# A change to a kernel

A Trainium2 kernel in raw Bass. Each change is traced through the code before it is run; then its result is given, and at the end why.

## The inputs

From the reference program:

~~~python
kernel_name = 'mk_gnn_ffn_d2_gnn_r8_ddf2d8'
~~~

The reference program's inputs, by name, type and shape:

~~~text
x: float32 [1250, 512]
src: int32 [21250]
dst: int32 [21250]
L0_gnn_Wl0: float32 [512, 512]
L0_gnn_bl0: float32 [512]
L0_gnn_Wr0: float32 [512, 512]
L0_gnn_Wl1: float32 [512, 512]
L0_gnn_bl1: float32 [512]
L0_gnn_Wr1: float32 [512, 512]
L0_ffn_w_q: float32 [512, 512]
L0_ffn_keys: float32 [8, 256, 2, 32]
L0_ffn_weight_down_embed: float32 [8192, 512]
L0_ffn_weight_up_embed: float32 [8192, 512]
L1_gnn_W1: float32 [512, 512]
L1_gnn_b1: float32 [512]
L1_gnn_W2: float32 [512, 512]
L1_gnn_b2: float32 [512]
L1_ffn_r_w1: float32 [512, 128]
L1_ffn_r_b1: float32 [128]
L1_ffn_r_w2: float32 [128, 3]
L1_ffn_r_b2: float32 [3]
L1_ffn_wq0: float32 [512, 512]
L1_ffn_wk0: float32 [512, 512]
L1_ffn_wv0: float32 [512, 512]
L1_ffn_wo0: float32 [512, 512]
L1_ffn_wq1: float32 [512, 512]
L1_ffn_wk1: float32 [512, 256]
L1_ffn_wv1: float32 [512, 256]
L1_ffn_wo1: float32 [512, 512]
L1_ffn_wq2: float32 [512, 512]
L1_ffn_wk2: float32 [512, 64]
L1_ffn_wv2: float32 [512, 64]
L1_ffn_wo2: float32 [512, 512]
~~~

## The kernel

This version passes the check below. Parts that the changes do not touch are left out, as marked.

~~~python
from contextlib import ExitStack
import concourse.bass as bass
from concourse import mybir
FP32 = mybir.dt.float32
BF16 = mybir.dt.bfloat16
FP16 = mybir.dt.float16
I32 = mybir.dt.int32
U32 = mybir.dt.uint32
ALU = mybir.AluOpType
ACT = mybir.ActivationFunctionType
X = mybir.AxisListType.X
NODES, D = 1250, 512
ROWS = 125
TILES = NODES // ROWS
FC = D // 128
EDGES = 21250
EROWS = 125
PER = 5
GROUPS = EDGES // (EROWS * PER)
WIN = 46
SLOTS = TILES + 1
WINDOWS = -(-NODES // WIN)
ADJ_W = NODES + WIN
OH_W = NODES + 3
HEADS, DKEY, KEYS, TOPK = 8, 32, 256, 16
GRID = TOPK * TOPK
DHEAD = 64
LN_EPS = 1e-5
BN_SCALE = float(1.0 / (1.0 + 1e-5) ** 0.5)
REPLACED = -3.0e38
TAKEN = -1.0e38
FREE = 1
GELU_A, GELU_C = 0.044715, 0.7978845608028654
KV_OPTS = (8, 4, 1)
SC = [(0, 512), (512, 1024), (1024, NODES)]
TB = [(0, 4), (4, 8), (8, TILES)]
def build(nc, a, out):
    ctx = ExitStack()
    with ctx:
        def sb(name, shape, dt=FP32):
            return ctx.enter_context(nc.sbuf_tensor(name, shape, dt))
        def sem(name):
            return ctx.enter_context(nc.semaphore(name))
        ds = bass.ds
# ... lines 45 to 47 left out
        xs = sb("xs", [128, TILES, D])
        wA = sb("wA", [128, FC, D])
        wB = sb("wB", [128, FC, D])
        wC = sb("wC", [128, FC, D])
        wD = sb("wD", [128, FC, D])
        wdT = sb("wdT", [128, FC, GRID])
        wu = sb("wu", [128, 2, D])
        sim = sb("sim", [128, HEADS, KEYS])
        grid = sb("grid", [128, HEADS, GRID])
        left = sb("left", [128, HEADS, GRID])
        row = sb("row", [128, D])
        colA = sb("colA", [128, FC, ROWS])
        colB = sb("colB", [128, FC, ROWS])
# ... lines 61 to 93 left out
        nmax = sb("nmax", [128, HEADS])
        psum_p = sb("psum_p", [128, HEADS])
        rinv = sb("rinv", [128, HEADS])
        ps = ctx.enter_context(nc.psum_tensor("ps", [128, 8, 512], FP32))
        xsf = xs[:, :, :].rearrange("p t n -> p (t n)")
        EG = EROWS * PER
# ... lines 100 to 119 left out
        def words(t):
            return t[:, :, :].rearrange("p a b -> p (a b)")
# ... lines 122 to 126 left out
        adjf = adj[:, :, :].rearrange("p a b -> p (a b)")
        vals = adjf[:, 0:TILES * D].rearrange("p (t n) -> p t n", n=D)
        probs = [adjf[0:ROWS, 5120 + 1250 * i:6370 + 1250 * i] for i in range(2)]
        probT = [adjf[0:ROWS, 7620 + 1250 * i:8870 + 1250 * i].rearrange("p (t n) -> p t n", n=ROWS) for i in range(2)]
        attn = adjf[0:ROWS, 10120:10632]
        outs = adjf[0:ROWS, 10632:11144]
        regAf = regA[:, :, :].rearrange("p t n -> p (t n)")
        keyT = regAf[:, 0:FC * NODES].rearrange("p (c n) -> p c n", n=NODES)
        x4T = regBf[:, 0:FC * NODES].rearrange("p (c n) -> p c n", n=NODES)
        rw1 = wdT[:, :, 0:128]
        def cols(bank):
            return ps[:, bank, 0:FC * ROWS].rearrange("p (c n) -> p c n", n=ROWS)
        psAgg, psTr, psQ = cols(0), cols(1), cols(3)
        psOut = ps[0:ROWS, 2, :]
# ... lines 141 to 146 left out
        def psS(i, c):
            return ps[0:ROWS, 3 * i + c, 0:SC[c][1] - SC[c][0]]
        def psSall(i):
            return ps[0:ROWS, 3 * i:3 * i + 3, :].rearrange("p a b -> p (a b)")[:, 0:NODES]
        psPT = ps[0:ROWS, 6, :]
        psPV = ps[0:ROWS, 7, :]
# ... lines 153 to 224 left out
        n_aggT = sem("n_aggT")
# ... lines 226 to 228 left out
        x3_done = sem("x3_done")
# ... lines 230 to 232 left out
        x4_tr = sem("x4_tr")
        x4_trT = sem("x4_trT")
# ... lines 235 to 242 left out
        kv_arrived = sem("kv_arrived")
        kv_ready = sem("kv_ready")
        qo_arrived = sem("qo_arrived")
        qo_ready = sem("qo_ready")
        k_cols = sem("k_cols")
        k_k = sem("k_k")
        k_kS = sem("k_kS")
        k_v = sem("k_v")
        k_vS = sem("k_vS")
        a_cols = sem("a_cols")
        a_q = sem("a_q")
        a_qT = sem("a_qT")
        a_s = sem("a_s")
        a_max = sem("a_max")
        a_exp = sem("a_exp")
        a_pt = sem("a_pt")
        a_ptS = sem("a_ptS")
        a_ptS2 = sem("a_ptS2")
        a_pv = sem("a_pv")
        a_dve = sem("a_dve")
        a_norm = sem("a_norm")
        a_otr = sem("a_otr")
        a_oT = sem("a_oT")
        a_o = sem("a_o")
        a_out = sem("a_out")
        stored = sem("stored")
        out_free = sem("out_free")
        FREED = (
# ... lines 271 to 273 left out
            n_aggT, x3_done, x4_tr, x4_trT, k_kS, k_v, k_vS, a_pt, a_ptS, a_ptS2,
            a_exp, a_o, a_out, out_free)
        block = ctx.enter_context(nc.Block())
        def w_view(ap):
            return ap.rearrange("(f p) n -> p f n", p=128)
        @block.sync
        def _(sp):
            sp.dma_start(src_i, a["src"].rearrange("(g e) -> g e", e=EG)).then_inc(edges_in, 16)
            sp.dma_start(dst_i, a["dst"].rearrange("(g e) -> g e", e=EG)).then_inc(edges_in, 16)
            sp.dma_start(regA[0:ROWS, :, :], a["x"].rearrange("(t p) n -> p t n", p=ROWS)).then_inc(x_in, 16)
            for freed in FREED:
                sp.sem_inc(freed, FREE)
            sp.dma_start(wA[:, :, :], w_view(a["Wl0T"])).then_inc(sage0_in, 16)
            sp.dma_start(wB[:, :, :], w_view(a["Wr0T"])).then_inc(sage0_in, 16)
            for i, n in enumerate(("bl0", "bl1", "b2")):
                sp.dma_start(biases[32 * i:32 * i + 1, :], a[n].rearrange("(o n) -> o n", o=1)).then_inc(bias_in, 16)
            sp.dma_start(wC[:, :, :], w_view(a["Wl1T"])).then_inc(sage1_in, 16)
            sp.dma_start(wD[:, :, :], w_view(a["Wr1T"])).then_inc(sage1_in, 16)
            sp.dma_start(wdT[:, :, :], w_view(a["wdT"][:, 0:GRID])).then_inc(expert_in, 16)
            sp.dma_start(wu[:, :, :], a["wu"][0:GRID, :].rearrange("(e p) n -> p e n", p=128)).then_inc(expert_in, 16)
            sp.dma_start(b1c[:, :], a["b1c"]).then_inc(b1_in, 16)
            sp.dma_start(rb1[:, :], a["rb1"].rearrange("(p o) -> p o", o=1)).then_inc(b1_in, 16)
            sp.dma_start(rw2[:, :], a["rw2"]).then_inc(b1_in, 16)
            sp.dma_start(rb2[:, :], a["rb2"].rearrange("(o n) -> o n", o=1)).then_inc(b1_in, 16)
            sp.wait_ge(s0_dense, TILES + FREE)
            sp.dma_start(wA[:, :, :], w_view(a["wq"])).then_inc(peer_in, 16)
            sp.wait_ge(keys_zero, 1)
            for h in range(HEADS):
                b = h % 4
                sp.dma_start(keyb[32 * b:32 * b + 32, h // 4, KEYS * b:KEYS * b + KEYS],
                             a["keysT"][0, h]).then_inc(peer_in, 16)
            with sp.Fori(0, TILES) as t:
                sp.wait_ge(x1_norm, t + FREE)
                sp.dma_start(xres[0:ROWS, :], a["x"].rearrange("(t p) n -> p t n", p=ROWS)[:, ds(t, 1), :]
                             ).then_inc(x_again, 16)
            sp.wait_ge(s1_dense, TILES + FREE)
            sp.dma_start(wC[:, :, :], w_view(a["W1"])).then_inc(gin_in, 16)
            sp.dma_start(wD[:, :, :], w_view(a["W2"])).then_inc(gin_in, 16)
            sp.wait_ge(f_hid, TILES + FREE)
            sp.dma_start(rw1, w_view(a["rw1"])).then_inc(router_in, 16)
            sp.wait_ge(r_sel, 1)
            sel = sp.value_load(seli[0:1, 0:1], min_val=0, max_val=2)
            for i, n_kv in enumerate(KV_OPTS):
                reps = HEADS // n_kv
                with sp.If(sel == i):
                    for w, n in ((wA, "wk"), (wB, "wv")):
                        for f in range(FC):
                            for r in range(reps):
                                dst = w[:, f, :].rearrange("p (k r d) -> p k r d", r=reps, d=DHEAD)[:, :, r, :]
                                sp.dma_start(dst, w_view(a[f"{n}{i}"])[:, f, :].rearrange("p (k d) -> p k d", d=DHEAD)
                                             ).then_inc(kv_arrived, 16)
                    sp.wait_ge(n_dense, TILES)
                    sp.dma_start(wC[:, :, :], w_view(a[f"wq{i}"])).then_inc(qo_arrived, 16)
                    sp.dma_start(wD[:, :, :], w_view(a[f"wo{i}"])).then_inc(qo_arrived, 16)
                    sp.wait_ge(kv_arrived, 16 * 2 * reps * FC)
            sp.sem_inc(kv_ready, 1)
            sp.wait_ge(qo_arrived, 32)
            sp.sem_inc(qo_ready, 1)
            with sp.Fori(0, TILES) as t:
                sp.wait_ge(a_out, t + 1 + FREE)
                sp.dma_start(out.rearrange("(t p) n -> p t n", p=ROWS)[:, ds(t, 1), :], outs).then_inc(stored, 16)
                sp.wait_ge(stored, 16 * t + 16)
                sp.sem_inc(out_free, 1)
            sp.wait_ge(stored, 16 * TILES)
        @block.gpsimd
        def _(g):
            nc.gpsimd.memset(ident[:, :], 0.0).then_inc(consts_set, 1)
            nc.gpsimd.memset(nhalf[:, :], -0.5).then_inc(consts_set, 1)
            nc.gpsimd.memset(ones_b[:, :], 1.0).then_inc(consts_set, 1)
            nc.gpsimd.memset(ones_r[:, :], 1.0).then_inc(consts_set, 1)
            g.wait_ge(consts_set, 4)
            nc.gpsimd.affine_select(out=ident[:, :], in_=ident[:, :], compare_op=ALU.not_equal, fill=1.0, base=0,
# ... lines 346 to 348 left out
            nc.gpsimd.iota(iota_w, pattern=[[1, WIN]], base=0, channel_multiplier=0,
                           allow_small_or_imprecise_dtypes=True).then_inc(iotas_set, 1)
            nc.gpsimd.memset(adjf, 0.0).then_inc(adj_zero, 1)
            def inv_std(n, dve_sem, dve_at, sem_out, b):
                g.wait_ge(dve_sem, dve_at)
                g.nop(nofuse=True)
                nc.gpsimd.tensor_scalar(rstd[0:ROWS, b:b + 1], mv[0:ROWS, b, 1:2], LN_EPS, None, ALU.add
                                        ).then_inc(sem_out, 1)
                g.wait_ge(sem_out, n + 1)
                nc.gpsimd.tensor_tensor(rstd[0:ROWS, b:b + 1], rstd[0:ROWS, b:b + 1], nhalf[0:ROWS, 0:1], ALU.pow
                                        ).then_inc(sem_out, 1)
# ... lines 360 to 413 left out
            def coefficients(t):
                g.wait_ge(b_pS, t + 1 + FREE)
                g.wait_ge(g_done, t + 1 + FREE)
                nc.gpsimd.tensor_tensor(coef[:, :], coef[:, :], gelu[:, :], ALU.mult).then_inc(b_coef, 1)
            def residual2(t):
                g.wait_ge(b_upS, t + 1 + FREE)
                nc.gpsimd.tensor_tensor(xs[0:ROWS, ds(t, 1), :], xs[0:ROWS, ds(t, 1), :], ups[0:ROWS, :].unsqueeze(1),
                                        ALU.add).then_inc(x2_done, 1)
# ... lines 422 to 452 left out
            with g.Fori(0, TILES) as t:
                g.wait_ge(x4_trT, TILES + FREE)
                g.wait_ge(k_v, t + FREE)
                g.nop(nofuse=True)
                nc.gpsimd.tensor_copy(colB[:, :, :], x4T[:, :, ds(t * ROWS, ROWS)]).then_inc(k_cols, 1)
            g.wait_ge(k_v, TILES + FREE)
            with g.Fori(0, TILES) as t:
                g.wait_ge(a_o, t + FREE)
                g.nop(nofuse=True)
                nc.gpsimd.tensor_copy(colB[:, :, :], x4T[:, :, ds(t * ROWS, ROWS)]).then_inc(a_cols, 1)
        @block.scalar
        def _(act):
            with act.Fori(0, TILES) as t:
                act.wait_ge(s0_tr, t + 1 + FREE)
                act.wait_ge(s0_dense, t + FREE)
                nc.scalar.copy(colB[:, :, :], psTr).then_inc(s0_trT, 1)
                act.wait_ge(s0_dense, t + 1 + FREE)
                nc.scalar.activation(regB[0:ROWS, ds(t, 1), :], psOut.unsqueeze(1), ACT.Relu).then_inc(s0_out, 1)
            def rows_T(t):
                act.wait_ge(s1_tr, t + 1)
                act.wait_ge(f_q, t + FREE)
                nc.scalar.copy(colB[:, :, :], psTr).then_inc(s1_trT, 1)
            def front(t):
                act.wait_ge(f_tr, t + 1 + FREE)
# ... lines 477 to 528 left out
            def x4_T(t):
                act.wait_ge(x4_tr, t + 1 + FREE)
                nc.scalar.copy(x4T[:, :, ds(t * ROWS, ROWS)], psTr).then_inc(x4_trT, 1)
# ... lines 532 to 544 left out
            act.wait_ge(r_hid, 1)
            nc.scalar.activation(hidr[:, :], psE[:, 0:1], ACT.Relu, bias=rb1[:, 0:1]).then_inc(r_hidS, 1)
            act.wait_ge(r_dve, 2)
            nc.scalar.activation(rt[0:1, 8:11], rt[0:1, 0:3], ACT.Exp, bias=rt[0:1, 4:5],
                                 accum_out=rt[0:1, 12:13]).then_inc(r_exp, 1)
            with act.Fori(0, TILES) as t:
                act.wait_ge(k_k, t + 1)
                nc.scalar.copy(keyT[:, :, ds(t * ROWS, ROWS)], psQ).then_inc(k_kS, 1)
            with act.Fori(0, TILES) as t:
                act.wait_ge(a_q, t + 1)
                nc.scalar.mul(colA[:, :, :], cols(6), DHEAD ** -0.5).then_inc(a_qT, 1)
                for h in range(HEADS):
                    if h >= 1:
                        act.wait_ge(a_pt, 3 * HEADS * t + 3 * h + FREE)
                        nc.scalar.copy(probT[(h - 1) % 2][:, 8:10, :],
                                       psPT[:, 0:2 * ROWS].rearrange("p (t n) -> p t n", n=ROWS)).then_inc(a_ptS2, 1)
                    act.wait_ge(a_max, HEADS * t + h + 1)
                    nc.scalar.activation(probs[h % 2], psSall(h % 2), ACT.Exp, bias=nmax[0:ROWS, h:h + 1],
                                         accum_out=psum_p[0:ROWS, h:h + 1]).then_inc(a_exp, 1)
                act.wait_ge(a_pt, 3 * HEADS * (t + 1) + FREE)
                nc.scalar.copy(probT[(HEADS - 1) % 2][:, 8:10, :],
                               psPT[:, 0:2 * ROWS].rearrange("p (t n) -> p t n", n=ROWS)).then_inc(a_ptS2, 1)
                act.wait_ge(a_otr, t + 1)
                nc.scalar.copy(colB[:, :, :], cols(6)).then_inc(a_oT, 1)
        @block.vector
        def _(v):
# ... lines 571 to 575 left out
            v.wait_ge(edge_dve, 3)
            nc.vector.tensor_scalar(rel_f, dst_f, bm[:, 0:1], None, ALU.subtract).then_inc(edge_dve, 1)
            v.wait_ge(edge_dve, 4)
            nc.vector.tensor_reduce(bm[:, 1:2], rel_f, X, ALU.max).then_inc(edge_dve, 1)
            v.wait_ge(edge_cols, 1)
            nc.vector.tensor_copy(src_c.rearrange("p g j -> p j g"),
# ... lines 582 to 674 left out
            def mean_T2(t):
                v.wait_ge(f_hid, t + FREE)
                mean_T(t, s1_agg, s1_dense, s1_aggT)
# ... lines 678 to 799 left out
            v.wait_ge(r_dve, 1)
            nc.vector.tensor_reduce(rt[0:1, 4:5], rt[0:1, 0:3], X, ALU.max, negate=True).then_inc(r_dve, 1)
            v.wait_ge(r_exp, 1)
            nc.vector.reciprocal(rt[0:1, 13:14], rt[0:1, 12:13]).then_inc(r_dve, 1)
            v.wait_ge(r_dve, 3)
            nc.vector.tensor_scalar(rt[0:1, 16:19], rt[0:1, 8:11], rt[0:1, 13:14], None, ALU.mult).then_inc(r_dve, 1)
            v.wait_ge(r_dve, 4)
            nc.vector.tensor_reduce(rt[0:1, 20:21], rt[0:1, 16:19], X, ALU.max).then_inc(r_dve, 1)
            v.wait_ge(r_dve, 5)
            nc.vector.tensor_scalar(rt[0:1, 24:27], rt[0:1, 16:19], rt[0:1, 20:21], None, ALU.is_lt).then_inc(r_dve, 1)
            v.wait_ge(r_dve, 6)
            nc.vector.tensor_scalar(rt[0:1, 28:29], rt[0:1, 25:26], 1.0, None, ALU.add).then_inc(r_dve, 1)
            v.wait_ge(r_dve, 7)
            nc.vector.tensor_tensor(seli[0:1, 0:1], rt[0:1, 28:29], rt[0:1, 24:25], ALU.mult).then_inc(r_sel, 1)
            with v.Fori(0, TILES) as t:
                v.wait_ge(k_v, t + 1 + FREE)
                nc.vector.tensor_copy(vals[0:ROWS, ds(t, 1), :], psOut.unsqueeze(1)).then_inc(k_vS, 1)
            def probs_T(t, h, c):
                lo, hi = TB[c]
                v.wait_ge(a_pt, 3 * HEADS * t + 3 * h + c + 1 + FREE)
                nc.vector.tensor_copy(probT[h % 2][:, lo:hi, :],
                                      psPT[:, 0:(hi - lo) * ROWS].rearrange("p (t n) -> p t n", n=ROWS)
                                      ).then_inc(a_ptS, 1)
            with v.Fori(0, TILES) as t:
                for h in range(HEADS):
                    if h >= 1:
                        probs_T(t, h - 1, 0)
                        probs_T(t, h - 1, 1)
                    v.wait_ge(a_s, HEADS * t + h + 1)
                    v.wait_ge(a_exp, HEADS * t + FREE)
                    nc.vector.tensor_reduce(nmax[0:ROWS, h:h + 1], psSall(h % 2), X, ALU.max, negate=True
                                            ).then_inc(a_max, 1)
                probs_T(t, HEADS - 1, 0)
                probs_T(t, HEADS - 1, 1)
                v.wait_ge(a_exp, HEADS * t + HEADS + FREE)
                nc.vector.reciprocal(rinv[0:ROWS, :], psum_p[0:ROWS, :]).then_inc(a_dve, 1)
                v.wait_ge(a_dve, t + 1)
                v.wait_ge(a_pv, HEADS * (t + 1))
                nc.vector.tensor_tensor(attn.rearrange("p (h d) -> p h d", d=DHEAD), psPV.rearrange("p (h d) -> p h d", d=DHEAD),
                                        rinv[0:ROWS, :].unsqueeze(2).broadcast_to([ROWS, HEADS, DHEAD]),
                                        ALU.mult).then_inc(a_norm, 1)
                v.wait_ge(a_o, t + 1 + FREE)
                v.wait_ge(out_free, t + FREE)
                nc.vector.tensor_tensor(outs.unsqueeze(1), ps[0:ROWS, 7, :].unsqueeze(1), xs[0:ROWS, ds(t, 1), :], ALU.add
                                        ).then_inc(a_out, 1)
        @block.tensor
        def _(pe):
# ... lines 847 to 855 left out
            tr(psE[0:1, 2 * PER * GROUPS:(2 * PER + 1) * GROUPS], bm[:, 0:1], idg)
            tr(psE[0:1, (2 * PER + 1) * GROUPS:(2 * PER + 2) * GROUPS], bm[:, 1:2], idg).then_inc(edge_cols, 1)
            def count(b, ohs):
                for t in range(TILES):
# ... lines 860 to 885 left out
            def transpose4(o, x):
                for f in range(FC):
                    last = tr(o[:, f, :], x[:, 128 * f:128 * f + 128], idr)
                return last
            def to_rows(o, lhs, w, start=True, stop=True):
                for f in range(FC):
                    last = mm(o, lhs[:, f, :], w[:, f, :], start=start and f == 0, stop=stop and f == FC - 1)
                return last
            def to_cols(o, w, rhs):
                for c in range(o.shape[1]):
                    for f in range(FC):
                        last = mm(o[:, c, :], w[:, f, 128 * c:128 * c + 128], rhs[:, f, :],
                                  start=f == 0, stop=f == FC - 1)
                return last
            def bias(o, i, stop):
                return mm(o, ones_r[32 * i:32 * i + 1, :], biases[32 * i:32 * i + 1, :], start=False, stop=stop)
# ... lines 902 to 970 left out
            def gin(t):
                pe.wait_ge(n_aggT, t + FREE)
                aggregate(t, regA).then_inc(n_agg, 1)
# ... lines 974 to 1000 left out
            pe.wait_ge(r_hidS, 1)
            mm(psE[0:1, 4:7], hidr[:, :], rw2[:, :], start=True, stop=True).then_inc(r_logit, 1)
            pe.wait_ge(kv_ready, 1)
            with pe.Fori(0, TILES) as t:
                pe.wait_ge(k_cols, t + 1)
                pe.wait_ge(k_kS, t + FREE)
                to_cols(psQ, wA, colB).then_inc(k_k, 1)
                pe.wait_ge(k_vS, t + FREE)
                to_rows(psOut, colB, wB).then_inc(k_v, 1)
            pe.wait_ge(qo_ready, 1)
            pe.wait_ge(k_kS, TILES + FREE)
            pe.wait_ge(k_vS, TILES + FREE)
            def score(t, h, c):
                r = slice(64 * (h % 2), 64 * (h % 2) + 64)
                if c == 0 and h >= 2:
                    pe.wait_ge(a_exp, HEADS * t + h - 1 + FREE)
                last = mm(psS(h % 2, c), colA[r, h // 2, :], keyT[r, h // 2, SC[c][0]:SC[c][1]], start=True, stop=True)
                if c == 2:
                    last.then_inc(a_s, 1)
            def prob_tr(t, h, c):
                lo, hi = TB[c]
                pe.wait_ge(a_exp, HEADS * t + h + 1 + FREE)
                if c == 0:
                    pe.wait_ge(a_ptS2, HEADS * t + h + FREE)
                else:
                    pe.wait_ge(a_ptS, 2 * HEADS * t + 2 * h + c + FREE)
                for k in range(lo, hi):
                    last = tr(psPT[:, ROWS * (k - lo):ROWS * (k - lo + 1)], probs[h % 2][:, ROWS * k:ROWS * (k + 1)], idr)
                last.then_inc(a_pt, 1)
            def prob_v(t, h):
                pe.wait_ge(a_ptS, 2 * HEADS * t + 2 * h + 2 + FREE)
                pe.wait_ge(a_ptS2, HEADS * t + h + 1 + FREE)
                for k in range(TILES):
                    last = mm(psPV[:, DHEAD * h:DHEAD * (h + 1)], probT[h % 2][:, k, :],
                              vals[0:ROWS, k, DHEAD * h:DHEAD * (h + 1)], start=k == 0, stop=k == TILES - 1)
                last.then_inc(a_pv, 1)
            with pe.Fori(0, TILES) as t:
                pe.wait_ge(a_cols, t + 1)
                pe.wait_ge(a_out, t + FREE)
                to_cols(cols(6), wC, colB).then_inc(a_q, 1)
                pe.wait_ge(a_qT, t + 1)
                for c in range(3):
                    score(t, 0, c)
                for h in range(HEADS):
                    for c in range(3):
                        if h + 1 < HEADS:
                            score(t, h + 1, c)
                        prob_tr(t, h, c)
                    if h >= 1:
                        prob_v(t, h - 1)
                prob_v(t, HEADS - 1)
                pe.wait_ge(a_norm, t + 1)
                transpose4(cols(6), attn).then_inc(a_otr, 1)
                pe.wait_ge(a_oT, t + 1)
                to_rows(ps[0:ROWS, 7, :], colB, wD).then_inc(a_o, 1)
def kernel(x, src, dst, L0_gnn_Wl0, L0_gnn_bl0, L0_gnn_Wr0, L0_gnn_Wl1, L0_gnn_bl1, L0_gnn_Wr1, L0_ffn_w_q,
# ... lines 1057 to 1073 left out
    for name, value in given.items():
        v = np.ascontiguousarray(value)
        arrays[f"in_{name}"] = v
        aps[name] = nc.dram_tensor(f"in_{name}", v.shape, mybir.dt.from_np(v.dtype), kind="ExternalInput").ap()
    out = nc.dram_tensor("out_x", (NODES, D), FP32, kind="ExternalOutput").ap()
# ... lines 1079 to 1082 left out
~~~

## The check

Each version is built for the chip and then run in the instruction-level simulator with its race detector on. The run must end, and the outputs must be finite and agree with the reference within bounds. A version can fail by a data race, a semaphore race, a deadlock, NaN or inf, wrong values, a read of memory that it has not written, or a refusal by the build. The simulator fills memory that was never written with NaN and refuses most reads of bytes that still belong to an earlier tile.

## Change 1, to the kernel above

~~~diff
--- before.py
+++ after.py
@@ -32,7 +32,8 @@
 FREE = 1
 GELU_A, GELU_C = 0.044715, 0.7978845608028654
 KV_OPTS = (8, 4, 1)
-SC = [(0, 512), (512, 1024), (1024, NODES)]
+SC = [[(0, 512), (512, 1024), (1024, NODES)], [(286, 798), (798, NODES), (0, 286)]]
+OWN = [(0, 1024), (286, NODES)]
 TB = [(0, 4), (4, 8), (8, TILES)]
 def build(nc, a, out):
     ctx = ExitStack()
@@ -52,9 +53,10 @@
         wD = sb("wD", [128, FC, D])
         wdT = sb("wdT", [128, FC, GRID])
         wu = sb("wu", [128, 2, D])
-        sim = sb("sim", [128, HEADS, KEYS])
-        grid = sb("grid", [128, HEADS, GRID])
-        left = sb("left", [128, HEADS, GRID])
+        work = sb("work", [128, 3, HEADS, KEYS])
+        sim = work[:, 0, :, :]
+        grid = work[:, 1, :, :]
+        left = work[:, 2, :, :]
         row = sb("row", [128, D])
         colA = sb("colA", [128, FC, ROWS])
         colB = sb("colB", [128, FC, ROWS])
@@ -92,7 +94,8 @@
         basei = sb("basei", [1, GROUPS], I32)
         flagi = sb("flagi", [1, 2], I32)
         nmax = sb("nmax", [128, HEADS])
-        psum_p = sb("psum_p", [128, HEADS])
+        psum_p = sb("psum_p", [128, 2, HEADS])
+        psums = sb("psums", [128, HEADS])
         rinv = sb("rinv", [128, HEADS])
         ps = ctx.enter_context(nc.psum_tensor("ps", [128, 8, 512], FP32))
         xsf = xs[:, :, :].rearrange("p t n -> p (t n)")
@@ -118,20 +121,25 @@
             "p (b j w) -> p b j w", b=2, j=PER)
         iota_n = regBf[0:EROWS, 3500:3500 + 640].bitcast(FP16)[:, 0:OH_W]
         def words(t):
-            return t[:, :, :].rearrange("p a b -> p (a b)")
+            return t.rearrange("p a b -> p (a b)")
         oh_src = [[oh_src0[:, j, :] for j in range(PER)],
                   [words((sim, sim, grid, grid, left)[j])[0:EROWS, 640 * (j % 2):640 * (j % 2) + 640].bitcast(BF16)[:, 0:OH_W]
                    for j in range(PER)]]
         rdeg = adj[:, TILES, 0:NODES]
         keyb = wB[:, :, :].rearrange("p a b -> p (a b)").rearrange("p (c n) -> p c n", c=2)
         adjf = adj[:, :, :].rearrange("p a b -> p (a b)")
-        vals = adjf[:, 0:TILES * D].rearrange("p (t n) -> p t n", n=D)
-        probs = [adjf[0:ROWS, 5120 + 1250 * i:6370 + 1250 * i] for i in range(2)]
-        probT = [adjf[0:ROWS, 7620 + 1250 * i:8870 + 1250 * i].rearrange("p (t n) -> p t n", n=ROWS) for i in range(2)]
-        attn = adjf[0:ROWS, 10120:10632]
-        outs = adjf[0:ROWS, 10632:11144]
+        key_h = adjf[:, 0:5000].bitcast(FP16).rearrange("p (h n) -> p h n", n=NODES)
+        key_l = adjf[:, 5000:10000].bitcast(FP16).rearrange("p (h n) -> p h n", n=NODES)
+        probs = [adjf[0:ROWS, 10000 + 1250 * i:11250 + 1250 * i] for i in range(2)]
+        cross = adjf[:, 10000:12500].bitcast(FP16).rearrange("p (c n) -> p c n", n=NODES)
+        attn = adjf[0:ROWS, 12500:13012]
+        outs = adjf[0:ROWS, 13012:13524]
+        vals = work[:, :, :, :].rearrange("p a b c -> p (a b c)")[0:ROWS, 0:TILES * D].bitcast(FP16).rearrange(
+            "p (t s n) -> p t s n", s=2, n=D)
+        probT = [w[0:ROWS, :, :].rearrange("p a b -> p (a b)")[:, 0:1250].bitcast(FP16).rearrange(
+            "p (s t n) -> p s t n", s=2, n=ROWS) for w in (wA, wB)]
         regAf = regA[:, :, :].rearrange("p t n -> p (t n)")
-        keyT = regAf[:, 0:FC * NODES].rearrange("p (c n) -> p c n", n=NODES)
+        query = regAf[:, 0:5000].bitcast(FP16).rearrange("p (h n) -> p h n", n=NODES)
         x4T = regBf[:, 0:FC * NODES].rearrange("p (c n) -> p c n", n=NODES)
         rw1 = wdT[:, :, 0:128]
         def cols(bank):
@@ -144,11 +152,10 @@
         psUp = ps[0:ROWS, 7, :]
         psAdj = [ps[:, i, 0:SLOTS * WIN].rearrange("p (s w) -> p s w", w=WIN) for i in range(2)]
         psE = ps[:, 2, :]
-        def psS(i, c):
-            return ps[0:ROWS, 3 * i + c, 0:SC[c][1] - SC[c][0]]
-        def psSall(i):
-            return ps[0:ROWS, 3 * i:3 * i + 3, :].rearrange("p a b -> p (a b)")[:, 0:NODES]
-        psPT = ps[0:ROWS, 6, :]
+        psf = ps[0:ROWS, :, :].rearrange("p a b -> p (a b)")
+        def psScore(i):
+            return psf[:, NODES * i:NODES * (i + 1)]
+        psTP = [ps[0:ROWS, 5 + i, :] for i in range(2)]
         psPV = ps[0:ROWS, 7, :]
         x_in = sem("x_in")
         edges_in = sem("edges_in")
@@ -246,34 +253,64 @@
         qo_ready = sem("qo_ready")
         k_cols = sem("k_cols")
         k_k = sem("k_k")
-        k_kS = sem("k_kS")
+        k_high = sem("k_high")
+        k_low = sem("k_low")
+        k_q = sem("k_q")
+        q_high = sem("q_high")
+        q_low = sem("q_low")
         k_v = sem("k_v")
-        k_vS = sem("k_vS")
-        a_cols = sem("a_cols")
-        a_q = sem("a_q")
-        a_qT = sem("a_qT")
-        a_s = sem("a_s")
+        v_high = sem("v_high")
+        v_low = sem("v_low")
+        crossed = sem("crossed")
+        a_score = sem("a_score")
         a_max = sem("a_max")
         a_exp = sem("a_exp")
-        a_pt = sem("a_pt")
-        a_ptS = sem("a_ptS")
-        a_ptS2 = sem("a_ptS2")
+        a_tr = sem("a_tr")
+        tr_act = sem("tr_act")
+        tr_dve = sem("tr_dve")
         a_pv = sem("a_pv")
-        a_dve = sem("a_dve")
+        a_inv = sem("a_inv")
         a_norm = sem("a_norm")
-        a_otr = sem("a_otr")
-        a_oT = sem("a_oT")
-        a_o = sem("a_o")
-        a_out = sem("a_out")
         stored = sem("stored")
         out_free = sem("out_free")
         FREED = (
             adj_added, s0_aggT, s0_tr, s0_trT, s0_dense, s0_out, s1_aggT, s1_dense,
             x1_norm, f_tr, f_trT, f_q, f_qT, f_simS, f_hid, f_hidT, p_top, p_grid,
             p_exp, p_weight, p_diag, b_p, b_pS, b_up, b_upS, g_done, x2_done,
-            n_aggT, x3_done, x4_tr, x4_trT, k_kS, k_v, k_vS, a_pt, a_ptS, a_ptS2,
-            a_exp, a_o, a_out, out_free)
+            n_aggT, x3_done, x4_tr, x4_trT, k_high, k_low, q_high, q_low, k_v, v_high, v_low,
+            tr_dve, out_free)
         block = ctx.enter_context(nc.Block())
+        def turns(t, h):
+            out_ = ["probs"] * 3 if (h >= 2 or not first(t)) and (not last_(t) or h < 2) else []
+            if not first(t) and h == 3:
+                out_ = out_ + ["attnT"]
+            if not first(t) and h == 4:
+                out_ = out_ + ["out"]
+            return out_
+        def first(t):
+            return isinstance(t, int) and t == 0
+        def last_(t):
+            return isinstance(t, int) and t == TILES
+        def turn(t, h, n):
+            kinds = [k for h_ in range(HEADS) for k in turns(1, h_)]
+            if first(t):
+                at, base = sum(len(turns(0, h_)) for h_ in range(h)) + n, 0
+                kinds = ["probs"] * (3 * HEADS - 6)
+                act = dve = max(at - 1, 0)
+                return at, at, act, dve
+            at = sum(len(turns(1, h_)) for h_ in range(h)) + n
+            if last_(t):
+                at = sum(len(turns(TILES, h_)) for h_ in range(h)) + n
+                kinds = [k for h_ in range(HEADS) for k in turns(TILES, h_)]
+            seq = ["probs", "probs"] + kinds
+            act = sum(k != "out" for k in seq[:at + 1]) - 2
+            dve = sum(k != "attnT" for k in seq[:at + 1]) - 2
+            n0, a0 = 3 * HEADS - 6, 3 * HEADS - 6
+            return at, n0 + (t - 1) * (3 * HEADS + 2) + at, a0 + (t - 1) * (3 * HEADS + 1) + act, \
+                a0 + (t - 1) * (3 * HEADS + 1) + dve
+        def OUT_DVE(t):
+            seq = [k for h_ in range(5) for k in turns(1, h_)]
+            return 3 * HEADS - 6 + t * (3 * HEADS + 1) + sum(k != "attnT" for k in seq)
         def w_view(ap):
             return ap.rearrange("(f p) n -> p f n", p=128)
         @block.sync
@@ -318,19 +355,33 @@
                 with sp.If(sel == i):
                     for w, n in ((wA, "wk"), (wB, "wv")):
                         for f in range(FC):
-                            for r in range(reps):
-                                dst = w[:, f, :].rearrange("p (k r d) -> p k r d", r=reps, d=DHEAD)[:, :, r, :]
-                                sp.dma_start(dst, w_view(a[f"{n}{i}"])[:, f, :].rearrange("p (k d) -> p k d", d=DHEAD)
-                                             ).then_inc(kv_arrived, 16)
+                            dst = w[:, f, :].rearrange("p (k r d) -> p k r d", r=reps, d=DHEAD)
+                            rows_ = w_view(a[f"{n}{i}"])[:, f, :].rearrange("p (k d) -> p k d", d=DHEAD)
+                            sp.dma_start(dst, rows_.unsqueeze(2).broadcast_to([128, n_kv, reps, DHEAD])
+                                         ).then_inc(kv_arrived, 16)
                     sp.wait_ge(n_dense, TILES)
                     sp.dma_start(wC[:, :, :], w_view(a[f"wq{i}"])).then_inc(qo_arrived, 16)
                     sp.dma_start(wD[:, :, :], w_view(a[f"wo{i}"])).then_inc(qo_arrived, 16)
-                    sp.wait_ge(kv_arrived, 16 * 2 * reps * FC)
+            sp.wait_ge(kv_arrived, 16 * 2 * FC)
             sp.sem_inc(kv_ready, 1)
             sp.wait_ge(qo_arrived, 32)
             sp.sem_inc(qo_ready, 1)
+            for part in range(2):
+                n = TILES // 2 * (part + 1)
+                at = slice(NODES // 2 * part, NODES // 2 * (part + 1))
+                sp.wait_ge(k_high, n + FREE)
+                sp.wait_ge(k_low, n + FREE)
+                for k in (key_h, key_l):
+                    kk = k.rearrange("p (c e) n -> p e c n", e=2)
+                    sp.dma_start(kk[64:128, 0, :, at], kk[0:64, 0, :, at]).then_inc(crossed, 16)
+                    sp.dma_start(kk[0:64, 1, :, at], kk[64:128, 1, :, at]).then_inc(crossed, 16)
+                sp.wait_ge(q_high, n + FREE)
+                sp.wait_ge(q_low, n + FREE)
+                qq = query.rearrange("p (c e) n -> p e c n", e=2)
+                sp.dma_start(qq[64:128, 0, :, at], cross[0:64, :, at]).then_inc(crossed, 16)
+                sp.dma_start(qq[0:64, 1, :, at], cross[64:128, :, at]).then_inc(crossed, 16)
             with sp.Fori(0, TILES) as t:
-                sp.wait_ge(a_out, t + 1 + FREE)
+                sp.wait_ge(tr_dve, OUT_DVE(t) + FREE)
                 sp.dma_start(out.rearrange("(t p) n -> p t n", p=ROWS)[:, ds(t, 1), :], outs).then_inc(stored, 16)
                 sp.wait_ge(stored, 16 * t + 16)
                 sp.sem_inc(out_free, 1)
@@ -450,16 +501,11 @@
                     inv_std(4 * u + 2 * b, ln3_dve, 4 * u + 2 * (b + 1), ln3_rstd, b)
             with g.Fori(0, TILES) as t:
                 inv_std(2 * t, x4_dve, 2 * t + 2, x4_rstd, 0)
+            g.wait_ge(x4_trT, TILES + FREE)
             with g.Fori(0, TILES) as t:
-                g.wait_ge(x4_trT, TILES + FREE)
                 g.wait_ge(k_v, t + FREE)
                 g.nop(nofuse=True)
                 nc.gpsimd.tensor_copy(colB[:, :, :], x4T[:, :, ds(t * ROWS, ROWS)]).then_inc(k_cols, 1)
-            g.wait_ge(k_v, TILES + FREE)
-            with g.Fori(0, TILES) as t:
-                g.wait_ge(a_o, t + FREE)
-                g.nop(nofuse=True)
-                nc.gpsimd.tensor_copy(colB[:, :, :], x4T[:, :, ds(t * ROWS, ROWS)]).then_inc(a_cols, 1)
         @block.scalar
         def _(act):
             with act.Fori(0, TILES) as t:
@@ -547,25 +593,61 @@
             act.wait_ge(r_dve, 2)
             nc.scalar.activation(rt[0:1, 8:11], rt[0:1, 0:3], ACT.Exp, bias=rt[0:1, 4:5],
                                  accum_out=rt[0:1, 12:13]).then_inc(r_exp, 1)
+            kk = key_h.rearrange("p (c e) n -> p e c n", e=2)
+            qq = query.rearrange("p (c e) n -> p e c n", e=2)
             with act.Fori(0, TILES) as t:
+                at = ds(t * ROWS, ROWS)
                 act.wait_ge(k_k, t + 1)
-                nc.scalar.copy(keyT[:, :, ds(t * ROWS, ROWS)], psQ).then_inc(k_kS, 1)
-            with act.Fori(0, TILES) as t:
-                act.wait_ge(a_q, t + 1)
-                nc.scalar.mul(colA[:, :, :], cols(6), DHEAD ** -0.5).then_inc(a_qT, 1)
+                nc.scalar.copy(kk[0:64, 0, :, at], psQ[0:64, :, :])
+                nc.scalar.copy(kk[64:128, 1, :, at], psQ[64:128, :, :]).then_inc(k_high, 1)
+                act.wait_ge(k_q, t + 1)
+                nc.scalar.mul(qq[0:64, 0, :, at], psTr[0:64, :, :], DHEAD ** -0.5)
+                nc.scalar.mul(cross[64:128, :, at], psTr[64:128, :, :], DHEAD ** -0.5).then_inc(q_high, 1)
+                act.wait_ge(k_v, t + 1 + FREE)
+                nc.scalar.copy(vals[:, ds(t, 1), 0, :], psOut.unsqueeze(1)).then_inc(v_high, 1)
+            def exp_head(t, h):
+                n = HEADS * t + h
+                act.wait_ge(a_max, n + 1)
+                if h == 0 and not first(t):
+                    act.wait_ge(a_inv, 2 * t - 1)
+                for i, (lo, hi) in enumerate((SC[h % 2][2], OWN[h % 2])):
+                    nc.scalar.activation(probs[h % 2][:, lo:hi], psScore(h % 2)[:, lo:hi], ACT.Exp,
+                                         bias=nmax[0:ROWS, h:h + 1], accum_out=psum_p[0:ROWS, i, h:h + 1]
+                                         ).then_inc(a_exp, 1)
+            def act_turn(t, h, n, kind):
+                _, number, *_ = turn(t, h, n)
+                if kind == "out":
+                    return
+                act.wait_ge(a_tr, number + 1)
+                bank = turn(t, h, n)[0] % 2
+                if kind == "attnT":
+                    nc.scalar.copy(colB[:, :, :], cols(5 + bank)).then_inc(tr_act, 1)
+                    return
+                lo, hi = TB[n]
+                if n == 0:
+                    i = HEADS * t + h - 2
+                    if not (first(t) and h < 4):
+                        act.wait_ge(a_pv, i - 1)
+                nc.scalar.copy(probT[h % 2][:, 0, lo:hi, :],
+                               psTP[bank][:, 0:(hi - lo) * ROWS].rearrange("p (t n) -> p t n", n=ROWS)
+                               ).then_inc(tr_act, 1)
+            def act_step(t, h):
+                kinds = turns(t, h)
+                if kinds:
+                    act_turn(t, h, 0, kinds[0])
+                if not first(t) and h == 0:
+                    exp_head(t - 1, HEADS - 1)
+                elif h >= 1 and not last_(t):
+                    exp_head(t, h - 1)
+                for n in range(1, len(kinds)):
+                    act_turn(t, h, n, kinds[n])
+            for h in range(HEADS):
+                act_step(0, h)
+            with act.Fori(1, TILES) as t:
                 for h in range(HEADS):
-                    if h >= 1:
-                        act.wait_ge(a_pt, 3 * HEADS * t + 3 * h + FREE)
-                        nc.scalar.copy(probT[(h - 1) % 2][:, 8:10, :],
-                                       psPT[:, 0:2 * ROWS].rearrange("p (t n) -> p t n", n=ROWS)).then_inc(a_ptS2, 1)
-                    act.wait_ge(a_max, HEADS * t + h + 1)
-                    nc.scalar.activation(probs[h % 2], psSall(h % 2), ACT.Exp, bias=nmax[0:ROWS, h:h + 1],
-                                         accum_out=psum_p[0:ROWS, h:h + 1]).then_inc(a_exp, 1)
-                act.wait_ge(a_pt, 3 * HEADS * (t + 1) + FREE)
-                nc.scalar.copy(probT[(HEADS - 1) % 2][:, 8:10, :],
-                               psPT[:, 0:2 * ROWS].rearrange("p (t n) -> p t n", n=ROWS)).then_inc(a_ptS2, 1)
-                act.wait_ge(a_otr, t + 1)
-                nc.scalar.copy(colB[:, :, :], cols(6)).then_inc(a_oT, 1)
+                    act_step(t, h)
+            for h in range(HEADS):
+                act_step(TILES, h)
         @block.vector
         def _(v):
             v.wait_ge(edges_in, 32)
@@ -811,37 +893,80 @@
             nc.vector.tensor_scalar(rt[0:1, 28:29], rt[0:1, 25:26], 1.0, None, ALU.add).then_inc(r_dve, 1)
             v.wait_ge(r_dve, 7)
             nc.vector.tensor_tensor(seli[0:1, 0:1], rt[0:1, 28:29], rt[0:1, 24:25], ALU.mult).then_inc(r_sel, 1)
+            kl = key_l.rearrange("p (c e) n -> p e c n", e=2)
+            kk = key_h.rearrange("p (c e) n -> p e c n", e=2)
+            qq = query.rearrange("p (c e) n -> p e c n", e=2)
             with v.Fori(0, TILES) as t:
-                v.wait_ge(k_v, t + 1 + FREE)
-                nc.vector.tensor_copy(vals[0:ROWS, ds(t, 1), :], psOut.unsqueeze(1)).then_inc(k_vS, 1)
-            def probs_T(t, h, c):
-                lo, hi = TB[c]
-                v.wait_ge(a_pt, 3 * HEADS * t + 3 * h + c + 1 + FREE)
-                nc.vector.tensor_copy(probT[h % 2][:, lo:hi, :],
-                                      psPT[:, 0:(hi - lo) * ROWS].rearrange("p (t n) -> p t n", n=ROWS)
-                                      ).then_inc(a_ptS, 1)
-            with v.Fori(0, TILES) as t:
+                at = ds(t * ROWS, ROWS)
+                v.wait_ge(k_high, t + 1 + FREE)
+                nc.vector.tensor_tensor(kl[0:64, 0, :, at], psQ[0:64, :, :], kk[0:64, 0, :, at], ALU.subtract)
+                nc.vector.tensor_tensor(kl[64:128, 1, :, at], psQ[64:128, :, :], kk[64:128, 1, :, at], ALU.subtract
+                                        ).then_inc(k_low, 1)
+                v.wait_ge(q_high, t + 1 + FREE)
+                nc.vector.scalar_tensor_tensor(cross[0:64, :, at], psTr[0:64, :, :], DHEAD ** -0.5,
+                                               qq[0:64, 0, :, at], ALU.mult, ALU.subtract)
+                nc.vector.scalar_tensor_tensor(qq[64:128, 1, :, at], psTr[64:128, :, :], DHEAD ** -0.5,
+                                               cross[64:128, :, at], ALU.mult, ALU.subtract).then_inc(q_low, 1)
+                v.wait_ge(v_high, t + 1 + FREE)
+                nc.vector.tensor_tensor(vals[:, ds(t, 1), 1, :], psOut.unsqueeze(1), vals[:, ds(t, 1), 0, :],
+                                        ALU.subtract).then_inc(v_low, 1)
+            def max_head(t, h):
+                n = HEADS * t + h
+                v.wait_ge(a_score, n + 1)
+                if not first(t):
+                    v.wait_ge(a_exp, 2 * (HEADS * (t - 1) + h + 1))
+                nc.vector.tensor_reduce(nmax[0:ROWS, h:h + 1], psScore(h % 2), X, ALU.max, negate=True
+                                        ).then_inc(a_max, 1)
+            def dve_turn(t, h, n, kind):
+                place, number, act_n, _ = turn(t, h, n)
+                bank = place % 2
+                if kind == "attnT":
+                    return
+                if kind == "out":
+                    v.wait_ge(a_tr, number + 1)
+                    v.wait_ge(out_free, t - 1 + FREE)
+                    nc.vector.tensor_tensor(outs.unsqueeze(1), psTP[bank].unsqueeze(1), xs[0:ROWS, ds(t - 1, 1), :],
+                                            ALU.add).then_inc(tr_dve, 1)
+                    return
+                lo, hi = TB[n]
+                v.wait_ge(tr_act, taken_act(t, h, n) + 1)
+                nc.vector.tensor_tensor(probT[h % 2][:, 1, lo:hi, :],
+                                        psTP[bank][:, 0:(hi - lo) * ROWS].rearrange("p (t n) -> p t n", n=ROWS),
+                                        probT[h % 2][:, 0, lo:hi, :], ALU.subtract).then_inc(tr_dve, 1)
+            def taken_act(t, h, n):
+                if first(t):
+                    return turn(t, h, n)[0]
+                k = [x for h_ in range(h) for x in turns(t if last_(t) else 1, h_)] + turns(t if last_(t) else 1, h)[:n]
+                return 3 * HEADS - 6 + (t - 1) * (3 * HEADS + 1) + sum(x != "out" for x in k)
+            def dve_step(t, h):
+                kinds = turns(t, h)
+                if not first(t) and h == 0:
+                    max_head(t - 1, HEADS - 1)
+                elif h >= 1 and not last_(t):
+                    max_head(t, h - 1)
+                for n, kind in enumerate(kinds):
+                    dve_turn(t, h, n, kind)
+                if not first(t) and h == 0:
+                    v.wait_ge(a_exp, 2 * HEADS * t)
+                    nc.vector.tensor_tensor(psums[0:ROWS, :], psum_p[0:ROWS, 0, :], psum_p[0:ROWS, 1, :], ALU.add
+                                            ).then_inc(a_inv, 1)
+                if not first(t) and h == 1:
+                    v.wait_ge(a_inv, 2 * t - 1)
+                    nc.vector.reciprocal(rinv[0:ROWS, :], psums[0:ROWS, :]).then_inc(a_inv, 1)
+                if not first(t) and h == 2:
+                    v.wait_ge(a_inv, 2 * t)
+                    v.wait_ge(a_pv, HEADS * t)
+                    nc.vector.tensor_tensor(attn.rearrange("p (h d) -> p h d", d=DHEAD),
+                                            psPV.rearrange("p (h d) -> p h d", d=DHEAD),
+                                            rinv[0:ROWS, :].unsqueeze(2).broadcast_to([ROWS, HEADS, DHEAD]),
+                                            ALU.mult).then_inc(a_norm, 1)
+            for h in range(HEADS):
+                dve_step(0, h)
+            with v.Fori(1, TILES) as t:
                 for h in range(HEADS):
-                    if h >= 1:
-                        probs_T(t, h - 1, 0)
-                        probs_T(t, h - 1, 1)
-                    v.wait_ge(a_s, HEADS * t + h + 1)
-                    v.wait_ge(a_exp, HEADS * t + FREE)
-                    nc.vector.tensor_reduce(nmax[0:ROWS, h:h + 1], psSall(h % 2), X, ALU.max, negate=True
-                                            ).then_inc(a_max, 1)
-                probs_T(t, HEADS - 1, 0)
-                probs_T(t, HEADS - 1, 1)
-                v.wait_ge(a_exp, HEADS * t + HEADS + FREE)
-                nc.vector.reciprocal(rinv[0:ROWS, :], psum_p[0:ROWS, :]).then_inc(a_dve, 1)
-                v.wait_ge(a_dve, t + 1)
-                v.wait_ge(a_pv, HEADS * (t + 1))
-                nc.vector.tensor_tensor(attn.rearrange("p (h d) -> p h d", d=DHEAD), psPV.rearrange("p (h d) -> p h d", d=DHEAD),
-                                        rinv[0:ROWS, :].unsqueeze(2).broadcast_to([ROWS, HEADS, DHEAD]),
-                                        ALU.mult).then_inc(a_norm, 1)
-                v.wait_ge(a_o, t + 1 + FREE)
-                v.wait_ge(out_free, t + FREE)
-                nc.vector.tensor_tensor(outs.unsqueeze(1), ps[0:ROWS, 7, :].unsqueeze(1), xs[0:ROWS, ds(t, 1), :], ALU.add
-                                        ).then_inc(a_out, 1)
+                    dve_step(t, h)
+            for h in range(HEADS):
+                dve_step(TILES, h)
         @block.tensor
         def _(pe):
             mm, tr = nc.tensor.matmul, nc.tensor.transpose
@@ -1001,58 +1126,89 @@
             pe.wait_ge(r_hidS, 1)
             mm(psE[0:1, 4:7], hidr[:, :], rw2[:, :], start=True, stop=True).then_inc(r_logit, 1)
             pe.wait_ge(kv_ready, 1)
+            pe.wait_ge(qo_ready, 1)
             with pe.Fori(0, TILES) as t:
+                xt = x4T[:, :, ds(t * ROWS, ROWS)]
+                pe.wait_ge(k_low, t + FREE)
+                to_cols(psQ, wA, xt).then_inc(k_k, 1)
+                pe.wait_ge(q_low, t + FREE)
+                to_cols(psTr, wC, xt).then_inc(k_q, 1)
                 pe.wait_ge(k_cols, t + 1)
-                pe.wait_ge(k_kS, t + FREE)
-                to_cols(psQ, wA, colB).then_inc(k_k, 1)
-                pe.wait_ge(k_vS, t + FREE)
+                pe.wait_ge(v_low, t + FREE)
                 to_rows(psOut, colB, wB).then_inc(k_v, 1)
-            pe.wait_ge(qo_ready, 1)
-            pe.wait_ge(k_kS, TILES + FREE)
-            pe.wait_ge(k_vS, TILES + FREE)
+            pe.wait_ge(crossed, 16 * 12)
+            pe.wait_ge(v_low, TILES + FREE)
             def score(t, h, c):
-                r = slice(64 * (h % 2), 64 * (h % 2) + 64)
-                if c == 0 and h >= 2:
-                    pe.wait_ge(a_exp, HEADS * t + h - 1 + FREE)
-                last = mm(psS(h % 2, c), colA[r, h // 2, :], keyT[r, h // 2, SC[c][0]:SC[c][1]], start=True, stop=True)
+                if c == 0 and not (first(t) and h < 2):
+                    pe.wait_ge(a_exp, 2 * (HEADS * t + h - 1))
+                if c == 2 and not (first(t) and h < 1):
+                    pe.wait_ge(a_exp, 2 * (HEADS * t + h - 1) + 1)
+                lo, hi = SC[h % 2][c]
+                o = psScore(h % 2)[:, lo:hi]
+                q = query[:, h, ds(t * ROWS, ROWS)]
+                mm(o, q, key_h[:, h, lo:hi], start=True, stop=False)
+                last = mm(o, q, key_l[:, h, lo:hi], start=False, stop=True)
                 if c == 2:
-                    last.then_inc(a_s, 1)
-            def prob_tr(t, h, c):
-                lo, hi = TB[c]
-                pe.wait_ge(a_exp, HEADS * t + h + 1 + FREE)
-                if c == 0:
-                    pe.wait_ge(a_ptS2, HEADS * t + h + FREE)
+                    last.then_inc(a_score, 1)
+            def pe_turn(t, h, n, kind):
+                place, number, act_n, dve_n = turn(t, h, n)
+                bank = place % 2
+                if not (first(t) and place < 2):
+                    pe.wait_ge(tr_act, act_n)
+                    pe.wait_ge(tr_dve, dve_n + FREE)
+                if kind == "attnT":
+                    pe.wait_ge(a_norm, t)
+                    transpose4(cols(5 + bank), attn).then_inc(a_tr, 1)
+                elif kind == "out":
+                    pe.wait_ge(tr_act, attn_taken(t))
+                    to_rows(psTP[bank], colB, wD).then_inc(a_tr, 1)
                 else:
-                    pe.wait_ge(a_ptS, 2 * HEADS * t + 2 * h + c + FREE)
-                for k in range(lo, hi):
-                    last = tr(psPT[:, ROWS * (k - lo):ROWS * (k - lo + 1)], probs[h % 2][:, ROWS * k:ROWS * (k + 1)], idr)
-                last.then_inc(a_pt, 1)
-            def prob_v(t, h):
-                pe.wait_ge(a_ptS, 2 * HEADS * t + 2 * h + 2 + FREE)
-                pe.wait_ge(a_ptS2, HEADS * t + h + 1 + FREE)
+                    lo, hi = TB[n]
+                    if n == 0:
+                        pe.wait_ge(a_exp, 2 * (HEADS * t + h - 1))
+                    for k in range(lo, hi):
+                        last = tr(psTP[bank][:, ROWS * (k - lo):ROWS * (k - lo + 1)],
+                                  probs[h % 2][:, ROWS * k:ROWS * (k + 1)], idr)
+                    last.then_inc(a_tr, 1)
+            def attn_taken(t):
+                k = [x for h_ in range(4) for x in turns(t if last_(t) else 1, h_)]
+                return 3 * HEADS - 6 + (t - 1) * (3 * HEADS + 1) + sum(x != "out" for x in k)
+            def taken_by_dve(t, h):
+                if first(t):
+                    return sum(len(turns(0, h_)) for h_ in range(h + 1))
+                k = [x for h_ in range(h + 1) for x in turns(t if last_(t) else 1, h_)]
+                return 3 * HEADS - 6 + (t - 1) * (3 * HEADS + 1) + sum(x != "attnT" for x in k)
+            def prob_v(t, h, step_t, step_h):
+                pe.wait_ge(tr_dve, (taken_by_dve(step_t, step_h - 1) if step_h else taken_before(step_t)) + FREE)
+                if h == 0 and not first(t):
+                    pe.wait_ge(a_norm, t)
                 for k in range(TILES):
-                    last = mm(psPV[:, DHEAD * h:DHEAD * (h + 1)], probT[h % 2][:, k, :],
-                              vals[0:ROWS, k, DHEAD * h:DHEAD * (h + 1)], start=k == 0, stop=k == TILES - 1)
+                    for i in range(2):
+                        for j in range(2):
+                            last = mm(psPV[:, DHEAD * h:DHEAD * (h + 1)], probT[h % 2][:, i, k, :],
+                                      vals[:, k, j, DHEAD * h:DHEAD * (h + 1)],
+                                      start=k == i == j == 0, stop=k == TILES - 1 and i == j == 1)
                 last.then_inc(a_pv, 1)
-            with pe.Fori(0, TILES) as t:
-                pe.wait_ge(a_cols, t + 1)
-                pe.wait_ge(a_out, t + FREE)
-                to_cols(cols(6), wC, colB).then_inc(a_q, 1)
-                pe.wait_ge(a_qT, t + 1)
-                for c in range(3):
-                    score(t, 0, c)
+            def taken_before(t):
+                return 3 * HEADS - 6 + (t - 1) * (3 * HEADS + 1)
+            def pe_step(t, h):
+                kinds = turns(t, h)
+                for c in range(max(3, len(kinds))):
+                    if c < 3 and not last_(t):
+                        score(t, h, c)
+                    if c < len(kinds):
+                        pe_turn(t, h, c, kinds[c])
+                if h < 3 and not first(t):
+                    prob_v(t - 1, h + 5, t, h)
+                elif h >= 3 and not last_(t):
+                    prob_v(t, h - 3, t, h)
+            for h in range(HEADS):
+                pe_step(0, h)
+            with pe.Fori(1, TILES) as t:
                 for h in range(HEADS):
-                    for c in range(3):
-                        if h + 1 < HEADS:
-                            score(t, h + 1, c)
-                        prob_tr(t, h, c)
-                    if h >= 1:
-                        prob_v(t, h - 1)
-                prob_v(t, HEADS - 1)
-                pe.wait_ge(a_norm, t + 1)
-                transpose4(cols(6), attn).then_inc(a_otr, 1)
-                pe.wait_ge(a_oT, t + 1)
-                to_rows(ps[0:ROWS, 7, :], colB, wD).then_inc(a_o, 1)
+                    pe_step(t, h)
+            for h in range(HEADS):
+                pe_step(TILES, h)
 def kernel(x, src, dst, L0_gnn_Wl0, L0_gnn_bl0, L0_gnn_Wr0, L0_gnn_Wl1, L0_gnn_bl1, L0_gnn_Wr1, L0_ffn_w_q,
            L0_ffn_keys, L0_ffn_weight_down_embed, L0_ffn_weight_up_embed, L1_gnn_W1, L1_gnn_b1, L1_gnn_W2,
            L1_gnn_b2, L1_ffn_r_w1, L1_ffn_r_b1, L1_ffn_r_w2, L1_ffn_r_b2, L1_ffn_wq0, L1_ffn_wk0, L1_ffn_wv0,
~~~

### Trace

1. Hunks in order.
- `SC` becomes two column splits, `OWN` is new.
- `sim`, `grid`, `left` become views of `work` [128,3,8,256].
- `psum_p` becomes [128,2,8]; `psums` is added.
- `adjf` is re-carved into `key_h`, `key_l`, `probs`/`cross`, `attn`, `outs`; `vals` moves to `work`, `probT` to `wA`/`wB`, `query` to `regA`.
- Scores go to `psf` columns 0..2499, transposes to banks 5 and 6, PV to bank 7.
- Semaphores are renamed; `turns`/`turn` count the transposes.
- sync: broadcast K/V loads, `crossed` copies, `OUT_DVE`.
- gpsimd: second colB loop dropped.
- scalar, vector, tensor: attention rewritten with fp16 high and low parts.

2. Sizes. `key_h` is 5000 fp32 words = 10000 fp16 = 8 x 1250, and `key_l` ends at 10000. `probs` covers 10000..12500, `cross` the same 2500 words = 4 x 1250 fp16. `outs` ends at 13524; adj holds at least 11 slots of ADJ_W = 1296, or 14256. `vals` needs 5120 of 6144 words and views 10 x 2 x 512 fp16. `probT` needs 1250 of 2048 words and views 2 x 10 x 125 fp16. All fit. Space grows by 64 B per partition.

3. PSUM banks. `psScore(0)` is 0..1249, banks 0, 1, 2 (columns 0..225). `psScore(1)` is 1250..2499, bank 2 from column 226, banks 3 and 4. For head parity 1: (286,798) gives 1536..2047, exactly bank 3; (798,1250) gives 2048..2499, bank 4; (0,286) gives 1250..1535, bank 2. Each matmul stays in one bank. Bank 2 is shared by chunk c=2 of both parities.

4. Does the start flag in bank 2 damage the other head's scores? Flag clearing affects bits, not data. Each c=2 chunk is written by two adjacent matmuls, start then accumulate, so no group is interrupted.

5. Can PE write bank 2 while ACT or DVE reads it? score(t,h,2) waits a_exp >= 2(n-1)+1, with n=8t+h. Each head yields two exps, the first over `SC[h%2][2]`, the bank 2 part. 2(n-1)+1 means heads 0..n-2 complete plus the first exp of head n-1. So head n-1's bank 2 part has been read by ACT; the max of n-1 preceded it. The remaining exp reads `OWN`: (0,1024) is banks 0, 1; (286,1250) is banks 3, 4. No bank 2. score(t,h,0) waits 2(n-1): heads up to n-2 are done, same parity bank free. For n=1, c=2 waits 1: first exp of head 0. Closed.

6. DVE max against ACT: max_head n waits a_score >= n+1. Score n's c=2 needs the first exp of n-1 done, so the max over bank 2 and own banks meets only the `OWN` exp of the other parity. ACT exp n waits a_max n+1. Exp n reads bank 2 part; max n+1 needs score n+1 c=2, which needs that exp. Closed.

7. Step order for PE at (0,1): score(0,1,0), c=1, then c=2 waits a_exp >= 1. ACT act_step(0,1) runs exp_head(0,0), waits a_max 1; DVE dve_step(0,1) runs max_head(0,0), waits a_score 1, given at PE step 0. No cycle. At (0,2): score(0,2,0) waits a_exp 2; then turn 0 for head 0 probs (h=2, `probs[0]`), waits a_exp >= 2(0+2-1)=2, head 0 done. ACT at (0,2): act_turn 0 first waits a_tr 1, then exp_head(0,1), which needs a_max 2 from DVE step (0,2), max_head first. PE score(0,2,2) waits a_exp 3, the first exp of head 1. ACT performs it after turn 0, whose transpose PE issued before. DVE: max_head(0,1), then turn 0. Closed.

8. Turn counts. t=0: h=2..7 give 18 turns, `3*HEADS-6`=18. t>=1: 3 per step, plus attnT at h=3 and out at h=4, 26 turns. 26 is even, so place parity continues; 18 even too. ACT takes 25 per t, DVE 25. `turn(1,0,0)`: at=0, seq[:1] = one probs, act = 1-2 = -1, so 18-1=17: the turn two back (number 16) taken by ACT means 17. Right. DVE 17+FREE likewise. For attnT at place 12: seq[:13] is 13, minus 2 = 11 → 29; turn 10 taken is 18+11. Right. For the last tile kinds are 3 at h=0, 3 at h=1, attnT at 6, out at 7. `turn`: attnT at=6, act=seq[:7]=5. Right. out: at=7, seq[:8] = 2+6 kinds... the eight are probs, so 6: turns 0..5. Right.

9. The place of attnT at t>=1. h=0,1,2 give 9; h=3 gives three probs at 9..11 and attnT at 12; h=4 three probs 13..15 and out at 16. PE out waits `attn_taken(t)`: 18+25(t-1)+13; ACT turns through place 12 are 13. Right. At t=TILES: 6+1=7. Right. `OUT_DVE(t)`: seq over five steps has 17 kinds less attnT = 16; 18+25t+16 for the out of tile t, performed at t+1, where base is 18+25t. Right. For the last tile t=9: base 18+225, actual out is at DVE 6 probs + 1 = 7, total 250. `OUT_DVE(9)` = 18+225+16 = 259. Does tr_dve ever reach 259+FREE? Its total is 18 + 9x25 + 7 = 250, where the loop `Fori(1, TILES)` has nine trips: 18+225=243, plus 7 = 250, plus FREE 251. The wait needs 260.

10. Is that count correct? `turns(TILES,h)`: "probs" appears when `(h >= 2 or not first(t)) and (not last_(t) or h < 2)`, so h=0,1 only: 6. Then attnT at h=3 and out at h=4. DVE increments tr_dve in out and in each probs, none in attnT: 7. `OUT_DVE` uses `turns(1, h_)` for a runtime t as well as the last. The sync loop is `sp.Fori(0, TILES)`, t runs to 9, and t=9 waits 18+225+16+1 = 260. Check with t=0: 18+16+1 = 35; DVE gives 18 + (places 0..16 without 12 = 16) + 1 = 35. Correct there. So only the final trip asks for 9 more increments than exist. No other printed line increments tr_dve beyond FREED's single one.

11. Consequence. At t=9 sync waits forever after all engines end; the last `dma_start` to `out` is never issued, and `sp.wait_ge(stored, 16 * TILES)` is not reached. This holds on every schedule.

12. Could something fail before? `crossed`: per part 4 key copies and 2 query copies, 6, x2 = 12 → 192. Right. `at` spans 0..625, five tiles. The SP waits n=5 then 10. Key copies for part 0 read only columns finished. `cross` halves are read by DMA for columns done; `probs` overwrite them only after PE has waited crossed. The exp follows the scores. Closed.

13. `query` 4 chunks: ACT writes qq[0:64, 0] high for even heads and cross[64:128] high for odd; DVE writes cross[0:64] low and qq[64:128, 1] low. The moved rows are query[64:128] even = low and query[0:64] odd = high. Keys repeat in both halves, so (high+low)·key over 128 rows. Right. ACT's two writes carry one increment on the second; completion is in FIFO order.

14. `wA`/`wB` become `probT` at the first turn, after projections finish: first transposes follow `v_low`, `crossed`. `colB` is written by ACT at attnT, after k_v. `wC` is read by PE before, `wD` stays. K/V broadcast waits moved outside If: 2 x 4 DMAs x16 = 128. Right. `work` as `vals`: old readers of `sim`/`grid` ended before the router.

15. Other engines' fit: `prob_v` at (t,0) handles head 5 of t-1, waiting 18+25(t-1)+FREE, all prior DVE turns. Heads 6, 7 follow at h=1, 2, and norm at DVE h=2 waits a_pv 8t. attnT at h=3 waits a_norm. No cycle: DVE's norm follows its h=2 turns, which PE issued before prob_v.

16. Forecast: the race and range questions close, but the last output wait asks for tr_dve >= 260 when the maximum is 251. The sync engine is expected to hang on tile 9.

Verdict before the run: it deadlocks (chance of passing: 4 in 100).

### Result

The version deadlocked.

~~~text
DeadlockException: Deadlock detected!
simulate(): machine quiescent with 5 timeline(s) still parked — deadlock:
  The program has branches, so an instruction said to be still to come may never run.
  Core 0: SP is stuck at I-4539 (FusedRegOps, just before kernel.py:385): tr_dve (Sem210) is 251 and must be >= 260. Everything found on this core that adds to it has run; SP I-93 (EventSemaphore, just before kernel.py:323) is the last in program order.
  Core 0: PL is stuck at I-4533 (EventSemaphore): barrier_Pool_Activation_PE_DVE_SP_gather (Sem96) is 3 and must be >= 4. SP I-4530 (Drain) would add 1, but comes 7 instructions after I-4539, where SP is stuck.
  Core 0: DVE is stuck at I-4529 (EventSemaphore, just after kernel.py:928): barrier_Pool_Activation_PE_DVE_SP_release (Sem97) is 0 and must be >= 1. PL I-4534 (EventSemaphore) would add 4, but comes 1 instruction after I-4533, where PL is stuck.
  Core 0: ACT is stuck at I-4525 (EventSemaphore, just after kernel.py:624): barrier_Pool_Activation_PE_DVE_SP_release (Sem97) is 0 and must be >= 1. PL I-4534 (EventSemaphore) would add 4, but comes 1 instruction after I-4533, where PL is stuck.
  Core 0: PE is stuck at I-4527 (EventSemaphore, just after kernel.py:1017): barrier_Pool_Activation_PE_DVE_SP_release (Sem97) is 0 and must be >= 1. PL I-4534 (EventSemaphore) would add 4, but comes 1 instruction after I-4533, where PL is stuck.
~~~

## Trying a fix

Steps 9 and 10 found this fault. SP waits for `tr_dve` >= 260, which is `OUT_DVE(9) + FREE`, while it stays at 251 because the last step has only seven DVE turns up to `out`. The barrier waits of PL, DVE, ACT and PE follow from it.

~~~diff
--- before.py
+++ after.py
@@ -310,5 +310,5 @@
                 a0 + (t - 1) * (3 * HEADS + 1) + dve
         def OUT_DVE(t):
-            seq = [k for h_ in range(5) for k in turns(1, h_)]
+            seq = [k for h_ in range(5) for k in turns(t + 1 if isinstance(t, int) else 1, h_)]
             return 3 * HEADS - 6 + t * (3 * HEADS + 1) + sum(k != "attnT" for k in seq)
         def w_view(ap):
@@ -381,9 +381,12 @@
                 sp.dma_start(qq[64:128, 0, :, at], cross[0:64, :, at]).then_inc(crossed, 16)
                 sp.dma_start(qq[0:64, 1, :, at], cross[64:128, :, at]).then_inc(crossed, 16)
-            with sp.Fori(0, TILES) as t:
+            def store(t):
                 sp.wait_ge(tr_dve, OUT_DVE(t) + FREE)
                 sp.dma_start(out.rearrange("(t p) n -> p t n", p=ROWS)[:, ds(t, 1), :], outs).then_inc(stored, 16)
                 sp.wait_ge(stored, 16 * t + 16)
                 sp.sem_inc(out_free, 1)
+            with sp.Fori(0, TILES - 1) as t:
+                store(t)
+            store(TILES - 1)
             sp.wait_ge(stored, 16 * TILES)
         @block.gpsimd
~~~

The nine looped stores keep their counts. The tenth stands alone with an integer, so `OUT_DVE(9)` takes `turns(TILES, h_)`: 18 + 225 + 7 = 250, and the wait becomes 251, reached exactly by DVE's last `out`. `stored` still ends at 160, and no space changes. The remaining risk is the comparison of values, which the deadlock kept from running; the banks, fp16 halves and final residual row appear consistent. Chance of passing: 88 in 100.

The patched version passed the check.

The pass confirms that 251 for the tenth store is reached and that the outputs agree within bounds, which settles the forecast's open comparison of values; the patched version was not run on a chip. It cures the fault: the nine looped waits keep their values, no order is added beyond the change's own, and the new attention stays whole. No edit was tested alone, so the need for each rests on reading the code.

## Why change 1 failed

The deciding rule comes from the code: a `wait_ge` above the sum of all increments never passes, on any schedule. A chip would hang too; the Trainium skill's page on debugging hangs lists unsatisfiable semaphore waits as a cause. Before the change, SP waited on `a_out`, which DVE incremented once for every tile, the last included, so no count of a shorter final step entered the wait.

The trace in hindsight. Steps 9 and 10 decided it, and step 11 drew the right result. The patched version has the same PSUM bank split, turn counts and `crossed` counts, so its pass supports steps 3 to 8, 12, 13 and 15 in the simulator; it settles nothing about the chip. Step 2's width of `adj` and step 14's claim that the old readers of `sim` and `grid` had ended rested on left-out lines. No second fault showed.

To carry over. When a software pipeline counts work on one semaphore and its drain step does less of that work than a full step, compute the wait for the last trip of every consumer from the drain's own sequence and compare it with the total of increments. A helper that tests for a plain integer last index cannot recognise it inside a runtime loop.
